# A change to a kernel

A Trainium2 kernel in Tile. Each change is traced through the code before it is run; then its result is given, and at the end why.

## The inputs

The reference program's inputs, by name, type and shape:

~~~text
x: float32 [4, 256, 256]
ctx_2048: float32 [4, 256, 256]
mask_BxS2_bk0: bool [4, 256]
L0_attn_Wq: float32 [256, 2048]
L0_attn_bq: float32 [2048]
L0_attn_Wk: float32 [256, 512]
L0_attn_bk: float32 [512]
L0_attn_Wv: float32 [256, 512]
L0_attn_bv: float32 [512]
L0_attn_Wo: float32 [2048, 256]
L0_attn_bo: float32 [256]
L0_ffn_c_fc: float32 [256, 1024]
L0_ffn_c_proj: float32 [256, 1024]
L1_attn_w_q: float32 [256, 256]
L1_attn_w_k: float32 [256, 256]
L1_attn_w_v: float32 [256, 256]
L1_attn_w_o: float32 [256, 256]
L1_xattn_wq: float32 [256, 256]
L1_xattn_bq: float32 [256]
L1_xattn_wkv: float32 [512, 256]
L1_xattn_bkv: float32 [512]
L1_xattn_wp: float32 [256, 256]
L1_xattn_bp: float32 [256]
L1_ffn_w1: float32 [1024, 256]
L1_ffn_b1: float32 [1024]
L1_ffn_w2: float32 [256, 1024]
L1_ffn_b2: float32 [256]
L2_attn_Wq: float32 [256, 256]
L2_attn_Wk: float32 [64, 256]
L2_attn_Wv: float32 [64, 256]
L2_attn_Wo: float32 [256, 256]
L2_ffn_router_w: float32 [8, 256]
L2_ffn_w1: float32 [8, 256, 64]
L2_ffn_w2: float32 [8, 64, 256]
L2_ffn_w3: float32 [8, 256, 64]
L3_attn_W_in: float32 [256, 1024]
L3_attn_conv_w: float32 [512, 1, 3]
L3_attn_conv_b: float32 [512]
L3_attn_W_x: float32 [512, 160]
L3_attn_W_dt: float32 [128, 512]
L3_attn_b_dt: float32 [512]
L3_attn_A_log: float32 [512, 16]
L3_attn_D: float32 [512]
L3_attn_W_out: float32 [512, 256]
L3_xattn_ln_w: float32 [256]
L3_xattn_ln_b: float32 [256]
L3_xattn_wq: float32 [2048, 256]
L3_xattn_wq_scale: float32 []
L3_xattn_q_in_scale: float32 [256]
L3_xattn_wqx: float32 [2048, 256]
L3_xattn_wqx_scale: float32 []
L3_xattn_qx_in_scale: float32 [256]
L3_xattn_wk: float32 [1024, 256]
L3_xattn_wk_scale: float32 []
L3_xattn_k_in_scale: float32 [256]
L3_xattn_wv: float32 [1024, 256]
L3_xattn_wv_scale: float32 []
L3_xattn_v_in_scale: float32 [256]
L3_xattn_w_kv_x: float32 [2048, 256]
L3_xattn_qln_w: float32 [128]
L3_xattn_qln_b: float32 [128]
L3_xattn_kln_w: float32 [128]
L3_xattn_kln_b: float32 [128]
L3_xattn_qxln_w: float32 [128]
L3_xattn_qxln_b: float32 [128]
L3_xattn_kxln_w: float32 [128]
L3_xattn_kxln_b: float32 [128]
L3_xattn_wproj: float32 [256, 4096]
L3_xattn_proj_w_scale: float32 []
L3_xattn_proj_in_scale: float32 []
L3_xattn_proj_smooth: float32 [4096]
L3_ffn_norm_w: float32 [256]
L3_ffn_router_w: float32 [32, 256]
L3_ffn_w1: float32 [32, 256, 256]
L3_ffn_w2: float32 [32, 128, 256]
L3_ffn_sg: float32 [256, 256]
L3_ffn_su: float32 [256, 256]
L3_ffn_sd: float32 [256, 256]
~~~

## The kernel

This version passes the check below. Parts that the changes do not touch are left out, as marked.

~~~python
import math
from contextlib import ExitStack
import numpy as np
import concourse.bass as bass
import concourse.tile as tile
from concourse import bass_isa, mybir
from concourse.masks import make_identity
from concourse._compat import with_exitstack
F32 = mybir.dt.float32
BF16 = mybir.dt.bfloat16
FP8 = mybir.dt.float8e4
I32 = mybir.dt.int32
U32 = mybir.dt.uint32
U8 = mybir.dt.uint8
AF = mybir.ActivationFunctionType
ALU = mybir.AluOpType
AX = mybir.AxisListType
P = 128
B = 4
S = 256
D = 256
NT = B * S // P
NEG = -1e30
ROUND = 12582912.0
class Kern:
    def __init__(self, tc, ctx, a):
        self.tc, self.nc, self.ctx, self.a = tc, tc.nc, ctx, a
        self.n = 0
        self.flip = 0
        pool = lambda name, **kw: ctx.enter_context(tc.tile_pool(name=name, **kw))
        self.cp = pool("const", bufs=1)
        self.wp = pool("weights", bufs=4)
        self.ps = pool("psum", bufs=1, space=bass.MemoryType.PSUM)
        self.work = None
    def t(self, shape, dtype=F32, tag=None, bufs=None, pool=None):
        self.n += 1
        name = f"{tag or 'c'}_{self.n}"
        kw = {} if bufs is None else {"bufs": bufs}
        return (pool or self.work).tile(list(shape), dtype, tag=tag or name, name=name, **kw)
    def const(self, shape, dtype=F32):
        return self.t(shape, dtype, pool=self.cp)
    def bank(self, tag="mm", dtype=F32):
        n = 512 if dtype == F32 else 1024
        return self.t([P, n], dtype, tag, {"mm": 4, "tr": 2, "acc": 2}[tag], self.ps)
    def wslot(self):
        return Slot(self.t([P, 4096], F32, "w", None, self.wp))
    def load(self, out, in_):
        self.nc.sync.dma_start(out, in_)
    def evict(self, out, in_):
        self.flip ^= 1
        if self.flip:
            self.nc.vector.tensor_copy(out, in_)
        else:
            self.nc.scalar.copy(out, in_)
    def evict_scale(self, out, in_, scale):
        self.flip ^= 1
        if self.flip:
            self.nc.vector.tensor_scalar_mul(out, in_, scale)
        else:
            self.nc.scalar.mul(out, in_, scale)
    def evict_affine(self, out, in_, scale, bias):
        self.flip ^= 1
        if self.flip:
            self.nc.vector.tensor_scalar(out, in_, scale, bias, ALU.mult, ALU.add)
        else:
            self.nc.scalar.activation(out, in_, AF.Identity, bias=bias, scale=scale)
    def rsqrt(self, x, eps, tag="rs"):
        nc, v = self.nc, self.nc.vector
# ... lines 69 to 76 left out
        for _ in range(3):
# ... lines 78 to 81 left out
    def stats(self, mv, x):
        n = x.shape[-1]
        k = -(-n // 512)
        st = self.t([P, k, 6], F32, "bnst", 4)
        for i in range(k):
            self.nc.vector.bn_stats(st[:, i, :], x[:, i * 512 : min(n, (i + 1) * 512)])
        self.nc.vector.bn_aggr(mv, st.rearrange("p k s -> p (k s)"))
    def layernorm(self):
        nc = self.nc
        for h in range(2):
            mv = self.t([P, 4, 2], F32, "lnmv", 2)
            for i in range(4):
                self.stats(mv[:, i, :], self.X[:, 4 * h + i, :])
            r = self.rsqrt(mv[:, :, 1], 1e-5, "ln")
            for i in range(4):
                t = 4 * h + i
                nc.vector.tensor_scalar(
                    self.XN[:, t, :], self.X[:, t, :], mv[:, i, 0:1], r[:, i : i + 1],
                    ALU.subtract, ALU.mult,
                )
    def to_features(self, out, src, evict=None):
        for h in range(2):
            for c in range(2):
                b = self.bank("tr")
                for i in range(4):
                    self.nc.tensor.transpose(
                        b[:, i * P : (i + 1) * P],
                        src[:, 4 * h + i, c * P : (c + 1) * P], self.identf,
                    )
                (evict or (lambda c, o, s: self.evict(o, s)))(
                    c, out[:, c, h * 512 : (h + 1) * 512], b
                )
    def transpose_bf(self, out, blocks):
        b = self.bank("tr", BF16)
        for i, s in enumerate(blocks):
            self.nc.tensor.transpose(b[:, i * P : (i + 1) * P], s, self.identb)
        self.evict(out, b[:, : len(blocks) * P])
    def add_rows(self, t, ps, scale=None):
        x = self.X[:, t, :]
        if scale is None:
            self.nc.vector.tensor_add(x, ps, x)
        else:
            self.nc.vector.scalar_tensor_tensor(x, ps, scale, x, ALU.mult, ALU.add)
    def add_bias(self, bc):
        for t in range(NT):
            self.nc.gpsimd.tensor_tensor(self.X[:, t, :], self.X[:, t, :], bc, ALU.add)
    def to_e4m3fn(self, q, v, tag="q8", bufs=2):
        ve = self.nc.vector
        n = v.shape[1]
        a8 = self.t([P, n], FP8, tag + "a", bufs)
        b8 = self.t([P, n], FP8, tag + "b", bufs)
        c = self.t([P, n], BF16, tag + "c", bufs)
        ve.tensor_scalar(a8, v, 240.0, -240.0, ALU.min, ALU.max, saturate=False)
        ve.tensor_scalar(b8, v, 0.5, None, ALU.mult, saturate=False)
        ve.tensor_scalar(c, b8, 120.0, -120.0, ALU.min, ALU.max)
        ve.tensor_tensor(c, b8, c, ALU.subtract)
        ve.scalar_tensor_tensor(q, c, 2.0, a8, ALU.mult, ALU.add)
# ... lines 139 to 143 left out
        sums = self.t([P, 1], F32, "tsum", 2)
# ... lines 145 to 155 left out
    def round_to(self, out, x, scale, tmp):
        v = self.nc.vector
        v.tensor_scalar(tmp, x, scale, ROUND, ALU.mult, ALU.add)
        v.tensor_scalar_sub(out, tmp, ROUND)
    def row_quant(self, x, num, eps, tag="rq"):
        v = self.nc.vector
        s = self.t([P, 2], F32, tag, 4)
        v.tensor_reduce(s[:, 0:1], x, AX.X, ALU.max, apply_absolute_value=True)
        v.tensor_scalar(s[:, 0:1], s[:, 0:1], 1.0 / num, eps / num, ALU.mult, ALU.max)
        v.reciprocal(s[:, 1:2], s[:, 0:1])
        return s[:, 0:1], s[:, 1:2]
    def setup(self):
        nc, a = self.nc, self.a
        self.X = self.const([P, NT, D])
        self.XN = self.const([P, NT, D])
        self.XNT = self.const([P, 2, B * S])
        self.C = self.const([P, NT, D])
        self.CT = self.const([P, 2, B * S])
        for h in range(2):
            s = slice(4 * h, 4 * h + 4)
            self.load(self.X[:, s, :], a["x"].rearrange("(t p) d -> p t d", p=P)[:, s, :])
        self.identf = self.const([P, P])
        make_identity(nc, self.identf)
        self.identb = self.const([P, P], BF16)
        nc.vector.tensor_copy(self.identb, self.identf)
        self.ones = self.const([P, P])
        nc.vector.memset(self.ones, 1.0)
        zero = self.const([P, P])
        nc.vector.memset(zero, 0.0)
        cm = self.const([P, P])
        nc.gpsimd.affine_select(
            cm, zero, pattern=[[-1, P]], compare_op=ALU.is_ge, fill=NEG, base=0,
            channel_multiplier=1,
        )
        self.causal = self.const([P, P], BF16)
        nc.vector.tensor_copy(self.causal, cm)
        self.sm = {}
        for name in SMALL:
            self.sm[name] = self.const(a[name].shape)
            nc.scalar.dma_start(self.sm[name], a[name])
    def load_ctx(self):
        self.load(self.C, self.a["ctx"].rearrange("(t p) d -> p t d", p=P))
    def exp_rows(self, sc, sums, widths=(S, S), scale=1.0):
        nc = self.nc
        mx = self.t([P, 2], F32, "smx", 4)
        pr = self.t([P, 2, S], F32, "prob", 3)
        if widths[0] == widths[1]:
            nc.vector.tensor_reduce(mx, sc, AX.X, ALU.max, negate=True)
        else:
            for t in range(2):
                nc.vector.tensor_reduce(
                    mx[:, t : t + 1], sc[:, t, : widths[t]], AX.X, ALU.max, negate=True
                )
        if scale != 1.0:
            nc.vector.tensor_scalar_mul(mx, mx, scale)
        for t in range(2):
            w = widths[t]
            nc.scalar.activation(
                pr[:, t, :w], sc[:, t, :w], AF.Exp, bias=mx[:, t : t + 1], scale=scale,
                accum_out=sums[:, t : t + 1],
            )
        return pr
    def probs_T(self, pr, ri):
        nc = self.nc
        dg = self.t([P, 2, P], F32, "diag", 3)
        for t in range(2):
            nc.gpsimd.tensor_scalar(dg[:, t, :], self.identf, ri[:, t : t + 1], 1.0, ALU.mult, ALU.mult)
        tb = self.bank("tr")
# ... lines 224 to 227 left out
        pt = self.t([P, 2, S], F32, "pt", 2)
        self.evict(pt.rearrange("p c s -> p (c s)"), tb)
        return pt
    def out_proj(self, t, o, w):
        nc = self.nc
        b = self.bank("tr")
        for c in range(2):
            nc.tensor.transpose(b[:, c * P : (c + 1) * P], o[:, c * P : (c + 1) * P], self.identf)
        oT = self.t([P, 2 * P], F32, "oT", 2)
        self.evict(oT, b[:, : 2 * P])
        ps = self.bank()
        for c in range(2):
            nc.tensor.matmul(ps[:, :D], oT[:, c * P : (c + 1) * P], w[:, c, :], start=c == 0, stop=c == 1)
        self.add_rows(t, ps[:, :D])
class Slot:
    def __init__(self, tile_):
        self.tile, self.at = tile_, 0
    def take(self, *shape, parts=P):
        n = math.prod(shape)
        v = self.tile[:parts, self.at : self.at + n]
        self.at += n
        assert self.at <= 4096
        if len(shape) == 2:
            v = v.rearrange("p (a b) -> p a b", a=shape[0])
        elif len(shape) == 3:
            v = v.rearrange("p (a b c) -> p a b c", a=shape[0], b=shape[1])
        return v
def rows(ap):
    return ap.rearrange("(c p) m -> p c m", p=P)
def l0_attn(k):
    nc, a = k.nc, k.a
    s0, s1, s2 = k.wslot(), k.wslot(), k.wslot()
    wk, wv = s0.take(2, 512), s0.take(2, 512)
    bv, bo = s0.take(512), s0.take(256)
    wq, wo = s1.take(2, 2048), s2.take(16, 256)
# ... lines 263 to 268 left out
    bq, bk = k.sm["L0_attn_bq"], k.sm["L0_attn_bk"]
# ... lines 270 to 274 left out
    for hf in range(2):
        tk = slice(hf * 512, hf * 512 + 512)
        kt = k.t([P, 4, 512], F32, "kt", 1)
        v = k.t([P, 4, 512], F32, "v", 1)
        ot = k.t([P, 16, 512], F32, "ot", 1)
# ... lines 280 to 290 left out
        for h in range(16):
            g = h // 4
            b = k.bank()
            for c in range(2):
                nc.tensor.matmul(b, wq[:, c, h * P : (h + 1) * P], k.XNT[:, c, tk], start=c == 0, stop=c == 1)
            qt = k.t([P, 512], F32, "qt", 2)
            nc.vector.tensor_scalar(qt, b, bq[:, h : h + 1], scale, ALU.add, ALU.mult)
            for j in range(2):
                attend(k, qt[:, j * S : (j + 1) * S], kt[:, g, j * S : (j + 1) * S],
                       v[:, 2 * j : 2 * j + 2, g * P : (g + 1) * P],
                       lambda o: k.evict(ot[:, h, j * S : (j + 1) * S], o))
        for t in range(4):
            b = k.bank("acc")
            for h in range(16):
                nc.tensor.matmul(b[:, :D], ot[:, h, t * P : (t + 1) * P], wo[:, h, :], start=h == 0, stop=h == 15)
            k.add_rows(4 * hf + t, b[:, :D])
def attend(k, qt, kt, v, done):
    nc = k.nc
    sc = k.bank().rearrange("p (t s) -> p t s", t=2)
    for t in range(2):
        nc.tensor.matmul(sc[:, t, :], qt[:, t * P : (t + 1) * P], kt, start=True, stop=True)
    sm = k.t([P, 2], F32, "ssum", 4)
    pr = k.exp_rows(sc, sm)
    ri = k.t([P, 2], F32, "sinv", 4)
    nc.vector.reciprocal(ri, sm)
    pt = k.probs_T(pr, ri)
    ob = k.bank("acc")
    for c in range(2):
        nc.tensor.matmul(ob[:, :S], v[:, c, :], pt[:, c, :], start=c == 0, stop=c == 1)
    done(ob[:, :S])
def attend_narrow(k, nh, dh, q, kk, v, causal):
    nc = k.nc
    sums = k.t([P, nh, 2], F32, "sums", 2)
    acc = [k.bank("acc") for _ in range(2)]
    blocks = [(0, 0), (0, 1), (1, 1)] if causal else [(0, 0), (0, 1), (1, 0), (1, 1)]
    for h in range(nh):
        sc = k.bank().rearrange("p (t s) -> p t s", t=2)
        qh, kh, vh = q(h), kk(h), v(h)
        widths = (P, S) if causal else (S, S)
        for t in range(2):
            nc.tensor.matmul(sc[:, t, : widths[t]], qh[:, t * P : (t + 1) * P], kh[:, : widths[t]],
                             start=True, stop=not causal)
            if causal:
                nc.tensor.matmul(sc[:, t, t * P : (t + 1) * P], k.identb, k.causal, start=False, stop=True)
        pr = k.exp_rows(sc, sums[:, h, :], widths)
        tb = k.bank("tr")
        for i, (c, t) in enumerate(blocks):
            nc.tensor.transpose(tb[:, i * P : (i + 1) * P], pr[:, t, c * P : (c + 1) * P], k.identf)
        pt = k.t([P, 512], F32, "pt", 3)
        w = len(blocks) * P
        k.evict(pt[:, :w], tb[:, :w])
        for t in range(2):
            use = [(i, c) for i, (c, tt) in enumerate(blocks) if tt == t]
            for n, (i, c) in enumerate(use):
                nc.tensor.matmul(acc[t][:, h * dh : (h + 1) * dh], pt[:, i * P : (i + 1) * P], vh[:, c, :],
                                 start=n == 0, stop=n == len(use) - 1)
    inv = k.t([P, nh, 2], F32, "sinv", 2)
    nc.vector.reciprocal(inv, sums)
    o = k.t([P, 2, nh * dh], F32, "o", 2)
    for t in range(2):
        nc.vector.tensor_tensor(
            o[:, t, :].rearrange("p (h d) -> p h d", d=dh),
            acc[t][:, : nh * dh].rearrange("p (h d) -> p h d", d=dh),
            inv[:, :, t : t + 1].to_broadcast([P, nh, dh]), ALU.mult,
        )
    return o
def l0_xattn(k):
    nc = k.nc
    k.layernorm()
    k.to_features(k.CT, k.C)
    nb = NT * 2
    xn = k.XN.rearrange("p t (c e) -> p (t c) e", e=P)
    cn = k.C.rearrange("p t (c e) -> p (t c) e", e=P)
    sx = k.t([P, nb], F32, "sx", 1)
    sw = k.t([P, nb], F32, "sw", 1)
    am = k.t([P, nb], F32, "am", 1)
    nc.vector.tensor_reduce(sx, xn, AX.X, ALU.max, apply_absolute_value=True)
    nc.vector.tensor_reduce(am, cn, AX.X, ALU.max, apply_absolute_value=True)
    nc.gpsimd.partition_all_reduce(sw, am, channels=P, reduce_op=bass_isa.ReduceOp.max)
    nc.vector.tensor_scalar(sx, sx, 1e-4, 1.0 / 448.0, ALU.max, ALU.mult)
    nc.vector.tensor_scalar(sw, sw, 1e-6, 1.0 / 448.0, ALU.max, ALU.mult)
    qs = []
    for src, s in ((cn, sw), (xn, sx)):
        inv = k.t([P, nb], F32, "inv", 2)
        nc.vector.reciprocal(inv, s)
        q = k.t([P, nb, P], BF16, "q", 2)
        for h in range(4):
            bl = slice(4 * h, 4 * h + 4)
            v = k.t([P, 4 * P], F32, "v", 2)
            nc.vector.tensor_tensor(
                v.rearrange("p (c e) -> p c e", e=P), src[:, bl, :],
                inv[:, bl].unsqueeze(2).to_broadcast([P, 4, P]), ALU.mult,
            )
            k.to_e4m3fn(q[:, bl, :].rearrange("p c e -> p (c e)"), v)
        qt = k.t([P, 2, B * S], BF16, "qt", 2)
        for c in range(2):
            k.transpose_bf(qt[:, c, :], [q[:, 2 * t + c, :] for t in range(NT)])
        qs.append(qt)
    wt, xt = qs
    for t in range(NT):
        b = t // 2
        ps = k.bank().rearrange("p (c n) -> p c n", c=2)
        for c in range(2):
            nc.tensor.matmul(ps[:, c, :], xt[:, c, t * P : (t + 1) * P], wt[:, c, b * S : (b + 1) * S],
                             start=True, stop=True)
        comb = k.t([P, 2, 2], F32, "comb", 2)
        for n in range(2):
            nc.vector.tensor_mul(comb[:, n, :], sx[:, 2 * t : 2 * t + 2],
                                 sw[:, 4 * b + 2 * n : 4 * b + 2 * n + 2])
        for n in range(2):
            for c in range(2):
                x = k.X[:, t, n * P : (n + 1) * P]
                nc.vector.scalar_tensor_tensor(x, ps[:, c, n * P : (n + 1) * P], comb[:, n, c : c + 1], x,
                                               ALU.mult, ALU.add)
def l0_ffn(k):
    nc, a = k.nc, k.a
    s = k.wslot()
    w1, w2 = s.take(2, 1024), s.take(8, 256)
# ... lines 409 to 417 left out
    for t in range(NT):
        h = k.t([P, 1024], F32, "h", 3)
        for n in range(2):
            ps = k.bank()
            for c in range(2):
                nc.tensor.matmul(ps, k.XNT[:, c, t * P : (t + 1) * P], q1[:, c, n * 512 : (n + 1) * 512],
                                 start=c == 0, stop=c == 1)
            nc.vector.tensor_scalar(h[:, n * 512 : (n + 1) * 512], ps, a1, 0.0, ALU.mult, ALU.max)
        nc.scalar.activation(h, h, AF.Square)
        sc, inv = k.row_quant(h, 255.0, 1e-5)
        q = k.t([P, 1024], BF16, "qh", 3)
        k.round_to(q, h, inv, h)
        qt = k.t([P, 1024], BF16, "qht", 3)
        k.transpose_bf(qt, [q[:, c * P : (c + 1) * P] for c in range(8)])
        o = k.t([P, 1], F32, "os", 3)
        nc.vector.tensor_mul(o, sc, a2)
        ps = k.bank("acc")
        for c in range(8):
            nc.tensor.matmul(ps[:, :D], qt[:, c * P : (c + 1) * P], q2[:, c, :], start=c == 0, stop=c == 7)
        k.add_rows(t, ps[:, :D], o)
def l1_attn(k):
    nc, a = k.nc, k.a
    s = k.wslot()
    wq, wk, wv, wo = s.take(2, 512), s.take(2, 512), s.take(2, 256), s.take(2, 256)
    for w, name in ((wq, "wq"), (wk, "wk"), (wv, "wv"), (wo, "wo")):
        k.load(w, rows(a["L1_attn_" + name]))
    k.layernorm()
    k.to_features(k.XNT, k.XN)
    for hf in range(2):
        tk = slice(hf * 512, hf * 512 + 512)
        qt = k.t([P, 4, 512], F32, "qt", 2)
        kt = k.t([P, 4, 512], F32, "kt", 2)
        v = k.t([P, 4, D], F32, "v", 2)
        for g in range(4):
            for w, o, sc in ((wq, qt, 0.25), (wk, kt, 1.0)):
                b = k.bank()
                for c in range(2):
                    nc.tensor.matmul(b, w[:, c, g * P : (g + 1) * P], k.XNT[:, c, tk], start=c == 0, stop=c == 1)
                k.evict_scale(o[:, g, :], b, sc)
        for t in range(4):
            b = k.bank()
            for c in range(2):
                nc.tensor.matmul(b[:, :D], k.XNT[:, c, hf * 512 + t * P : hf * 512 + (t + 1) * P], wv[:, c, :],
                                 start=c == 0, stop=c == 1)
            k.evict(v[:, t, :], b[:, :D])
        for j in range(2):
            o = attend_narrow(
                k, 16, 16, lambda h: head16(qt, h, j), lambda h: head16(kt, h, j),
                lambda h: v[:, 2 * j : 2 * j + 2, h * 16 : (h + 1) * 16], True,
            )
            for t in range(2):
                k.out_proj(4 * hf + 2 * j + t, o[:, t, :], wo)
def head16(x, h, j):
    r = 32 * (h % 4)
    return x[r : r + 16, h // 4, j * S : (j + 1) * S]
def l1_xattn(k):
    nc, a = k.nc, k.a
    s, s2 = k.wslot(), k.wslot()
    wq, wk, wv, wp = s.take(4, 256), s.take(2, 512), s.take(2, 256), s.take(2, 256)
    bv, bp = s2.take(256), s2.take(256)
    for w, name in ((wq, "wq"), (wk, "wk"), (wv, "wv"), (wp, "wp")):
        k.load(w, rows(a["L1_xattn_" + name]))
    k.load(bv, a["L1_xattn_bv"].partition_broadcast(P))
    k.load(bp, a["L1_xattn_bp"].partition_broadcast(P))
    bq, bk = k.sm["L1_xattn_bq"], k.sm["L1_xattn_bk"]
    def qdq(x, tag):
        o = k.t([P, D], F32, tag, 3)
        sc, inv = k.row_quant(x, 127.0, 1e-8 * 127.0)
        k.round_to(o, x, inv, o)
        nc.vector.tensor_scalar_mul(o, o, sc)
        return o
    def turned(out, x):
        b = k.bank("tr")
        for c in range(2):
            nc.tensor.transpose(b[:, c * P : (c + 1) * P], x[:, c * P : (c + 1) * P], k.identf)
        k.evict(out, b[:, : 2 * P].rearrange("p (c n) -> p c n", c=2))
    wqT = k.t([P, 2, 512], F32, "wqT", 1)
    for g in range(4):
        turned(wqT[:, :, g * P : (g + 1) * P], qdq(wq[:, g, :], "wdq"))
    wpT = k.t([P, 2, 256], F32, "wpT", 1)
    for g in range(2):
        turned(wpT[:, :, g * P : (g + 1) * P], qdq(wp[:, g, :], "wdq"))
    k.layernorm()
    for t in range(NT):
        turned(k.XNT[:, :, t * P : (t + 1) * P], qdq(k.XN[:, t, :], "xdq"))
    k.add_bias(bp)
    for hf in range(2):
        tk = slice(hf * 512, hf * 512 + 512)
        qt = k.t([P, 4, 512], F32, "qt", 1)
        kt = k.t([P, 4, 512], F32, "kt", 1)
        v = k.t([P, 4, D], F32, "v", 2)
        for g in range(4):
            for w, src, o, bias, sc in ((wqT, k.XNT, qt, bq, 0.25), (wk, k.CT, kt, bk, 1.0)):
                b = k.bank()
                for c in range(2):
                    nc.tensor.matmul(b, w[:, c, g * P : (g + 1) * P], src[:, c, tk], start=c == 0, stop=c == 1)
                nc.vector.tensor_scalar(o[:, g, :], b, bias[:, g : g + 1], sc, ALU.add, ALU.mult)
        for t in range(4):
            b = k.bank()
            for c in range(2):
                nc.tensor.matmul(b[:, :D], k.CT[:, c, hf * 512 + t * P : hf * 512 + (t + 1) * P], wv[:, c, :],
                                 start=c == 0, stop=c == 1)
            nc.vector.tensor_add(v[:, t, :], b[:, :D], bv)
        for j in range(2):
            o = attend_narrow(
                k, 16, 16, lambda h: head16(qt, h, j), lambda h: head16(kt, h, j),
                lambda h: v[:, 2 * j : 2 * j + 2, h * 16 : (h + 1) * 16], False,
            )
            for t in range(2):
                k.out_proj(4 * hf + 2 * j + t, qdq(o[:, t, :], "odq"), wpT)
def l1_ffn(k):
    nc, a = k.nc, k.a
    s, s2 = k.wslot(), k.wslot()
    w1, w2 = s.take(2, 1024), s.take(8, 256)
    b1, b2 = s2.take(1024), s2.take(256)
    k.load(w1, rows(a["L1_ffn_w1T"]))
    k.load(w2, rows(a["L1_ffn_w2T"]))
    k.load(b1, a["L1_ffn_b1"].partition_broadcast(P))
    k.load(b2, a["L1_ffn_b2"].partition_broadcast(P))
    q1 = k.t([P, 2, 1024], BF16, "q1", 1)
    q2 = k.t([P, 8, 256], BF16, "q2", 1)
    flat = lambda w: w.rearrange("p c m -> p (c m)")
    a1 = k.ternary(flat(q1), flat(w1), 1e-8)
    a2 = k.ternary(flat(q2), flat(w2), 1e-8)
    k.layernorm()
    k.add_bias(b2)
    def quant(x, n, tag):
        mv = k.t([P, 2], F32, "qmv", 4)
        k.stats(mv, x)
        r = k.rsqrt(mv[:, 1:2], 1e-5, "q")
        y = k.t([P, n], F32, tag + "y", 2)
        nc.vector.tensor_scalar(y, x, mv[:, 0:1], r, ALU.subtract, ALU.mult)
        sc, inv = k.row_quant(y, 127.0, 1e-5)
        q = k.t([P, n], BF16, tag + "q", 2)
        k.round_to(q, y, inv, y)
        qt = k.t([P, n], BF16, tag + "t", 2)
        k.transpose_bf(qt, [q[:, c * P : (c + 1) * P] for c in range(n // P)])
        return qt, sc
    for t in range(NT):
        qt, sc = quant(k.XN[:, t, :], D, "a")
        o = k.t([P, 2], F32, "os", 3)
        nc.vector.tensor_mul(o[:, 0:1], sc, a1)
        h = k.t([P, 1024], F32, "h", 2)
        for n in range(2):
            ns = slice(n * 512, (n + 1) * 512)
            ps = k.bank()
            for c in range(2):
                nc.tensor.matmul(ps, qt[:, c * P : (c + 1) * P], q1[:, c, ns], start=c == 0, stop=c == 1)
            nc.vector.scalar_tensor_tensor(h[:, ns], ps, o[:, 0:1], b1[:, ns], ALU.mult, ALU.add)
        nc.scalar.activation(h, h, AF.Gelu)
        qt, sc = quant(h, 1024, "b")
        nc.vector.tensor_mul(o[:, 1:2], sc, a2)
        ps = k.bank("acc")
        for c in range(8):
            nc.tensor.matmul(ps[:, :D], qt[:, c * P : (c + 1) * P], q2[:, c, :], start=c == 0, stop=c == 7)
        k.add_rows(t, ps[:, :D], o[:, 1:2])
def l2_attn(k):
    nc, a = k.nc, k.a
    s = k.wslot()
    wq, wk, wv, wo = s.take(2, 1024), s.take(2, 256), s.take(2, 64), s.take(2, 256)
    for w, name in ((wq, "wq"), (wk, "wk"), (wv, "wv"), (wo, "wo")):
        k.load(w, rows(a["L2_attn_" + name]))
    k.layernorm()
    k.to_features(k.XNT, k.XN)
    for hf in range(2):
        tk = slice(hf * 512, hf * 512 + 512)
        qt = k.t([P, 8, 512], F32, "qt", 1)
        kt = k.t([P, 2, 512], F32, "kt", 2)
        v = k.t([P, 4, 64], F32, "v", 2)
        for w, o, n, sc in ((wq, qt, 8, 1.0 / math.sqrt(8.0)), (wk, kt, 2, 1.0)):
            for i in range(n):
                b = k.bank()
                for c in range(2):
                    nc.tensor.matmul(b, w[:, c, i * P : (i + 1) * P], k.XNT[:, c, tk], start=c == 0, stop=c == 1)
                k.evict_scale(o[:, i, :], b, sc)
        for t in range(4):
            b = k.bank()
            for c in range(2):
                nc.tensor.matmul(b[:, :64], k.XNT[:, c, hf * 512 + t * P : hf * 512 + (t + 1) * P], wv[:, c, :],
                                 start=c == 0, stop=c == 1)
            k.evict(v[:, t, :], b[:, :64])
        for j in range(2):
            js = slice(j * S, (j + 1) * S)
            def q(h):
                g = h // 4
                r = 32 * (g % 4)
                return qt[r : r + 8, (g // 4) * 4 + h % 4, js]
            def kk(h):
                g = h // 4
                r = 32 * (g % 4)
                return kt[r : r + 8, g // 4, js]
            vv = lambda h: v[:, 2 * j : 2 * j + 2, (h // 4) * 8 : (h // 4 + 1) * 8]
            o = attend_narrow(k, 32, 8, q, kk, vv, True)
            for t in range(2):
                k.out_proj(4 * hf + 2 * j + t, o[:, t, :], wo)
def l2_xattn(k):
    nc, a = k.nc, k.a
    mrow = k.t([1, B * S // 4], I32, "mrow", 1)
    k.load(mrow, a["mask"].rearrange("(o n) -> o n", o=1))
    mall = k.t([P, B * S // 4], I32, "mall", 1)
    k.load(mall, a["mask"].partition_broadcast(P))
    bias = k.t([1, B * S], F32, "bias", 1)
    nc.vector.tensor_scalar(bias, mrow.bitcast(U8), -NEG, NEG, ALU.mult, ALU.add)
    valid = k.t([P, B], F32, "valid", 1)
    nc.vector.tensor_reduce(valid, mall.bitcast(U8).rearrange("p (b s) -> p b s", b=B), AX.X, ALU.max)
    k.layernorm()
    k.to_features(k.XNT, k.XN)
    for b in range(B):
        bs = slice(b * S, (b + 1) * S)
        sc = k.bank().rearrange("p (t s) -> p t s", t=2)
        for t in range(2):
            ts_ = slice(b * S + t * P, b * S + (t + 1) * P)
            for c in range(2):
                nc.tensor.matmul(sc[:, t, :], k.XNT[:, c, ts_], k.CT[:, c, bs], start=c == 0, stop=False)
            nc.tensor.matmul(sc[:, t, :], k.ones[0:1, :], bias[:, bs], start=False, stop=True)
        sm = k.t([P, 2], F32, "ssum", 2)
        pr = k.exp_rows(sc, sm, scale=1.0 / 16.0)
        ri = k.t([P, 2], F32, "sinv", 2)
        nc.vector.reciprocal(ri, sm)
        nc.vector.tensor_scalar_mul(ri, ri, valid[:, b : b + 1])
        pt = k.probs_T(pr, ri)
        for t in range(2):
            o = k.bank("acc")
            for c in range(2):
                nc.tensor.matmul(o[:, :D], pt[:, c, t * P : (t + 1) * P], k.C[:, 2 * b + c, :],
                                 start=c == 0, stop=c == 1)
            k.add_rows(2 * b + t, o[:, :D])
# ... lines 645 to 661 left out
    nc.gpsimd.iota(it, pattern=[[1, n]], base=0, channel_multiplier=0)
# ... lines 663 to 673 left out
def router(k, w, n):
    nc = k.nc
    b = k.bank()
    for t in range(NT):
        for c in range(2):
            nc.tensor.matmul(b[:, t * n : (t + 1) * n], k.XNT[:, c, t * P : (t + 1) * P], w[:, c, :],
                             start=c == 0, stop=c == 1)
    lg = k.t([P, NT, n], F32, "logits", 1)
    k.evict(lg, b[:, : NT * n].rearrange("p (t n) -> p t n", n=n))
    return lg
# ... lines 684 to 686 left out
    w1, w3, w2, rw = s.take(2, 512), s.take(2, 512), s.take(4, 256), s.take(2, 8)
# ... lines 688 to 696 left out
    w1, w3, w2 = cast
# ... lines 698 to 703 left out
    for hf in range(2):
        tk = slice(hf * 512, hf * 512 + 512)
# ... lines 706 to 765 left out
        ps = k.bank()
# ... lines 767 to 770 left out
        ps = k.bank()
# ... lines 772 to 787 left out
        nc.scalar.activation(flat(e), flat(e), AF.Exp, scale=-1.0)
# ... lines 789 to 826 left out
def l3_xattn(k):
# ... lines 828 to 840 left out
        sc = sm[n + "_in_scale"]
        inv = k.t([P, 2], F32, "isc", 2)
# ... lines 843 to 862 left out
    for hg in range(4):
        sa, sb = k.wslot(), k.wslot()
        wq, wqx, wk, wv = sa.take(2, 512), sa.take(2, 512), sa.take(2, 256), sa.take(2, 256)
# ... lines 866 to 875 left out
        for b in range(B):
# ... lines 877 to 879 left out
            for t in range(2):
                ts_ = slice(b * S + t * P, b * S + (t + 1) * P)
                def product(ps, src, w):
                    for c in range(2):
                        nc.tensor.matmul(ps, src[:, c, ts_], w[:, c, :], start=c == 0, stop=c == 1)
# ... lines 885 to 932 left out
            for t in range(2):
# ... lines 934 to 937 left out
                k.add_rows(2 * b + t, ps[:, :D], psc)
def fp8_of(k, out, x, inv, scale):
    v = k.nc.vector
    n = x.shape[1]
# ... lines 942 to 948 left out
    k.to_e4m3fn(q, y, bufs=1)
    k.nc.scalar.mul(out, q, scale)
def l3_ffn(k):
# ... lines 952 to 957 left out
    nw = k.sm["L3_ffn_norm_w"]
# ... lines 959 to 970 left out
    def hidden(act, wg, wu):
        for hf in range(2):
            tk = slice(hf * 512, hf * 512 + 512)
            pg, pu = k.bank(), k.bank()
            for ps, w in ((pg, wg), (pu, wu)):
                for c in range(2):
                    nc.tensor.matmul(ps, w[:, c, :], k.XNT[:, c, tk], start=c == 0, stop=c == 1)
            sl = k.t([P, 512], F32, "silu", 3)
            nc.scalar.activation(sl, pg, AF.Silu)
            v.tensor_mul(act[:, tk], pu, sl)
# ... lines 981 to 984 left out
    for t in range(NT):
        ps = k.bank("acc")
        for c in range(2):
            nc.tensor.matmul(ps[:, :D], act[c][:, t * P : (t + 1) * P], sd[:, c, :], start=c == 0, stop=c == 1)
        k.add_rows(t, ps[:, :D])
    for q in range(8):
        s = k.wslot()
        w1 = s.take(4, 2, 256)
        w2 = s.take(4, 256)
        es = slice(4 * q, 4 * q + 4)
        k.load(w1, a["L3_ffn_w1"][es].rearrange("e (c p) m -> p e c m", p=P))
        k.load(w2, a["L3_ffn_w2"][es].rearrange("e p m -> p e m"))
        for i in range(4):
            e = 4 * q + i
            act = k.t([P, B * S], F32, "act", 3)
            hidden(act, w1[:, i, :, :P], w1[:, i, :, P:])
            for t in range(NT):
                ps = k.bank("acc")
                nc.tensor.matmul(ps[:, :D], act[:, t * P : (t + 1) * P], w2[:, i, :], start=True, stop=True)
                k.add_rows(t, ps[:, :D], g[:, t, e : e + 1])
BLOCKS = [
    l0_attn, l0_xattn, l0_ffn, l1_attn, l1_xattn, l1_ffn,
    l2_attn, l2_xattn, l2_ffn, l3_attn, l3_xattn, l3_ffn,
]
@with_exitstack
def decoder(ctx: ExitStack, tc: tile.TileContext, a, out, blocks=None):
    k = Kern(tc, ctx, a)
    k.setup()
    for f in BLOCKS if blocks is None else blocks:
        with tc.tile_pool(name=f.__name__, bufs=1) as work:
            k.work = work
            f(k)
    for h in range(2):
        s = slice(4 * h, 4 * h + 4)
        k.load(out.rearrange("(t p) d -> p t d", p=P)[:, s, :], k.X[:, s, :])
def _columns(v, n):
    return v.reshape(-1, n).T
def _spread(w, groups, heads, dh, stride=32):
    w = w.reshape(w.shape[0], groups, heads, dh)
    o = np.zeros((w.shape[0], groups, P // stride, stride), w.dtype)
    o[:, :, :heads, :dh] = w
    return o.reshape(w.shape[0], groups * P)
SMALL = [
    "L0_attn_bq", "L0_attn_bk", "L1_xattn_bq", "L1_xattn_bk",
# ... lines 1029 to 1059 left out
    wq = i["L2_attn_Wq"].T.reshape(D, 2, 4, 4, 8).transpose(0, 1, 3, 2, 4)
# ... lines 1061 to 1088 left out
def build(arrays, blocks=None):
    import concourse.bacc as bacc
    nc = bacc.Bacc("TRN2", target_bir_lowering=False, num_devices=1)
    aps = {}
    for name, v in arrays.items():
        aps[name] = nc.dram_tensor(
            f"in_{name}_dram", v.shape, mybir.dt.from_np(v.dtype), kind="ExternalInput"
        ).ap()
    out = nc.dram_tensor("out_0_dram", (B * S, D), F32, kind="ExternalOutput").ap()
    with tile.TileContext(nc) as tc:
        decoder(tc, aps, out, blocks)
    return nc
def kernel(**inputs):
    from concourse.bass_utils import run_bass_kernel_spmd
    arrays = {n: np.ascontiguousarray(v) for n, v in layout({n: np.asarray(v) for n, v in inputs.items()}).items()}
    nc = build(arrays)
    r = run_bass_kernel_spmd(nc, [{f"in_{n}_dram": v for n, v in arrays.items()}], core_ids=[0])
    return r.results[0]["out_0_dram"].reshape(B, S, D)
~~~

## The check

Each version is built for the chip and then run in the instruction-level simulator with its race detector on. The run must end, and the outputs must be finite and agree with the reference within bounds. A version can fail by a data race, a semaphore race, a deadlock, NaN or inf, wrong values, a read of memory that it has not written, or a refusal by the build. The simulator fills memory that was never written with NaN and refuses most reads of bytes that still belong to an earlier tile. Tile gives a tile its slot at its first write; tiles of one tag take their slots in the order in which the code first writes them, while other ready work may be reordered; a deadlock over slots is found when the kernel is built.

## Change 1, to the kernel above

~~~diff
--- before.py
+++ after.py
@@ -30,7 +30,7 @@
         pool = lambda name, **kw: ctx.enter_context(tc.tile_pool(name=name, **kw))
         self.cp = pool("const", bufs=1)
         self.wp = pool("weights", bufs=4)
-        self.ps = pool("psum", bufs=1, space=bass.MemoryType.PSUM)
+        self.ps = None
         self.work = None
     def t(self, shape, dtype=F32, tag=None, bufs=None, pool=None):
         self.n += 1
@@ -41,7 +41,12 @@
         return self.t(shape, dtype, pool=self.cp)
     def bank(self, tag="mm", dtype=F32):
         n = 512 if dtype == F32 else 1024
+        if self.paired and tag != "acc":
+            return self.pair(dtype)[:, 0, :]
         return self.t([P, n], dtype, tag, {"mm": 4, "tr": 2, "acc": 2}[tag], self.ps)
+    def pair(self, dtype=F32):
+        n = 512 if dtype == F32 else 1024
+        return self.t([P, 2, n], dtype, "pair", 3, self.ps)
     def wslot(self):
         return Slot(self.t([P, 4096], F32, "w", None, self.wp))
     def load(self, out, in_):
@@ -180,15 +185,18 @@
         nc.vector.tensor_copy(self.identb, self.identf)
         self.ones = self.const([P, P])
         nc.vector.memset(self.ones, 1.0)
-        zero = self.const([P, P])
-        nc.vector.memset(zero, 0.0)
-        cm = self.const([P, P])
-        nc.gpsimd.affine_select(
-            cm, zero, pattern=[[-1, P]], compare_op=ALU.is_ge, fill=NEG, base=0,
-            channel_multiplier=1,
-        )
         self.causal = self.const([P, P], BF16)
-        nc.vector.tensor_copy(self.causal, cm)
+        self.causalT = self.const([P, P], BF16)
+        with self.tc.tile_pool(name="setup", bufs=1) as sp:
+            zero = self.t([P, P], pool=sp)
+            nc.vector.memset(zero, 0.0)
+            for o, sign in ((self.causal, 1), (self.causalT, -1)):
+                m = self.t([P, P], pool=sp)
+                nc.gpsimd.affine_select(
+                    m, zero, pattern=[[-sign, P]], compare_op=ALU.is_ge, fill=NEG, base=0,
+                    channel_multiplier=sign,
+                )
+                nc.vector.tensor_copy(o, m)
         self.sm = {}
         for name in SMALL:
             self.sm[name] = self.const(a[name].shape)
@@ -318,42 +326,133 @@
     for c in range(2):
         nc.tensor.matmul(ob[:, :S], v[:, c, :], pt[:, c, :], start=c == 0, stop=c == 1)
     done(ob[:, :S])
-def attend_narrow(k, nh, dh, q, kk, v, causal):
-    nc = k.nc
-    sums = k.t([P, nh, 2], F32, "sums", 2)
-    acc = [k.bank("acc") for _ in range(2)]
-    blocks = [(0, 0), (0, 1), (1, 1)] if causal else [(0, 0), (0, 1), (1, 0), (1, 1)]
-    for h in range(nh):
-        sc = k.bank().rearrange("p (t s) -> p t s", t=2)
-        qh, kh, vh = q(h), kk(h), v(h)
-        widths = (P, S) if causal else (S, S)
+class Narrow:
+    def __init__(self, k, n4, dh, share, causal, heads):
+        self.k, self.n4, self.dh, self.share, self.causal, self.heads = k, n4, dh, share, causal, heads
+        nc = k.nc
+        self.one = k.t([P, 1], F32, "onec", 1)
+        nc.vector.tensor_reduce(
+            self.one, k.identf.rearrange("p (j r) -> p j r", r=32)[:, :, dh], AX.X, ALU.add
+        )
+        self.mt = k.t([P, 2, n4, P], F32, "mt", 1)
+        nc.gpsimd.memset(self.mt, 0.0)
+        nkv = 4 * n4 // share
+        self.v = []
+        for n in range(2):
+            v = k.t([P, 4, nkv, 32], F32, f"vp{n}", 1)
+            nc.gpsimd.memset(v, 0.0)
+            nc.gpsimd.memset(v[:, :, :, dh : dh + 1], 1.0)
+            self.v.append(v)
+    def mask(self, pairs, m, second):
+        if self.causal:
+            for j in range(4):
+                for at in (0, second):
+                    self.k.nc.tensor.matmul(pairs[j // 2][:, j % 2, at : at + P], self.k.identb, m,
+                                            start=at == 0, stop=False, skip_group_check=True)
+    def maxima(self, qt, kt):
+        k, nc = self.k, self.k.nc
+        mt = self.mt
+        for i in range(self.n4):
+            pr = [k.pair() for _ in range(2)]
+            self.mask(pr, k.causal, 3 * P)
+            pr = [p.rearrange("p h (t s) -> p h t s", t=2) for p in pr]
+            for t in range(2):
+                w = P if self.causal and t == 0 else S
+                for j in range(4):
+                    r = slice(32 * j, 32 * j + self.dh)
+                    nc.tensor.matmul(pr[j // 2][:, j % 2, t, :w], qt[r, i, t * P : (t + 1) * P],
+                                     kt[r, i // self.share, :w], start=t == 0 and not self.causal, stop=t == 1,
+                                     skip_group_check=True)
+            for p in range(2):
+                for t in range(2):
+                    w = P if self.causal and t == 0 else S
+                    c = mt[:, t, i, :].rearrange("p (j r) -> p j r", r=32)[:, 2 * p : 2 * p + 2, self.dh]
+                    nc.vector.tensor_reduce(c, pr[p][:, :, t, :w], AX.X, ALU.max, negate=True)
+            yield
+    def queries(self, qt):
+        k, nc = self.k, self.k.nc
+        mt = self.mt
+        qa = k.t([P, self.n4, S], F32, "qa", 2)
+        for g in range(self.n4 // 4):
+            b = k.pair().rearrange("p b (i s) -> p (b i) s", i=2)
+            for i in range(4):
+                for t in range(2):
+                    nc.tensor.transpose(b[:, i, t * P : (t + 1) * P], mt[:, t, 4 * g + i, :], k.identf)
+            for h in range(2):
+                s = slice(4 * g + 2 * h, 4 * g + 2 * h + 2)
+                nc.vector.tensor_tensor(qa[:, s, :], b[:, 2 * h : 2 * h + 2, :], qt[:, s, :], ALU.add)
+        return qa
+    def outputs(self, qa, kt, v, ot):
+        k, nc = self.k, self.k.nc
+        dh = self.dh
+        for i in range(self.n4):
+            st = [k.pair() for _ in range(2)]
+            g = i // self.share
+            w1 = P if self.causal else S
+            self.mask(st, k.causalT, 2 * P)
+            for c in range(2):
+                w = S if c == 0 else w1
+                for j in range(4):
+                    r = slice(32 * j, 32 * j + dh + 1)
+                    nc.tensor.matmul(st[j // 2][:, j % 2, c * S : c * S + w], kt[r, g, c * P : (c + 1) * P],
+                                     qa[r, i, S - w :], start=c == 0 and not self.causal, stop=c == 1,
+                                     skip_group_check=True)
+            pt = []
+            for p in range(2):
+                o = k.t([P, 2, S + w1], F32, "pt", 3)
+                nc.scalar.activation(o, st[p][:, :, : S + w1], AF.Exp)
+                pt.append(o)
+            if i % 2 == 0:
+                acc = k.bank("acc").rearrange("p (i s) -> p i s", i=2)
+            for c in range(2):
+                w = S if c == 0 else w1
+                for j in range(4):
+                    hd = 4 * g + j
+                    nc.tensor.matmul(acc[32 * j : 32 * j + 32, i % 2, S - w :], v[:, c, hd, :],
+                                     pt[j // 2][:, j % 2, c * S : c * S + w], start=c == 0, stop=c == 1,
+                                     skip_group_check=True)
+            if i % 2:
+                k.evict(ot[:, i - 1 : i + 1, :], acc)
+            yield
+    def rows(self, ot):
+        k, nc = self.k, self.k.nc
+        dh, n4 = self.dh, self.n4
+        o = k.t([P, 2, 4 * n4 * dh], F32, "o", 2)
         for t in range(2):
-            nc.tensor.matmul(sc[:, t, : widths[t]], qh[:, t * P : (t + 1) * P], kh[:, : widths[t]],
-                             start=True, stop=not causal)
-            if causal:
-                nc.tensor.matmul(sc[:, t, t * P : (t + 1) * P], k.identb, k.causal, start=False, stop=True)
-        pr = k.exp_rows(sc, sums[:, h, :], widths)
-        tb = k.bank("tr")
-        for i, (c, t) in enumerate(blocks):
-            nc.tensor.transpose(tb[:, i * P : (i + 1) * P], pr[:, t, c * P : (c + 1) * P], k.identf)
-        pt = k.t([P, 512], F32, "pt", 3)
-        w = len(blocks) * P
-        k.evict(pt[:, :w], tb[:, :w])
-        for t in range(2):
-            use = [(i, c) for i, (c, tt) in enumerate(blocks) if tt == t]
-            for n, (i, c) in enumerate(use):
-                nc.tensor.matmul(acc[t][:, h * dh : (h + 1) * dh], pt[:, i * P : (i + 1) * P], vh[:, c, :],
-                                 start=n == 0, stop=n == len(use) - 1)
-    inv = k.t([P, nh, 2], F32, "sinv", 2)
-    nc.vector.reciprocal(inv, sums)
-    o = k.t([P, 2, nh * dh], F32, "o", 2)
-    for t in range(2):
-        nc.vector.tensor_tensor(
-            o[:, t, :].rearrange("p (h d) -> p h d", d=dh),
-            acc[t][:, : nh * dh].rearrange("p (h d) -> p h d", d=dh),
-            inv[:, :, t : t + 1].to_broadcast([P, nh, dh]), ALU.mult,
-        )
-    return o
+            for g in range(n4 // 4):
+                b = k.bank("tr")
+                for i in range(4):
+                    nc.tensor.transpose(b[:, i * P : (i + 1) * P], ot[:, 4 * g + i, t * P : (t + 1) * P], k.identf)
+                b = b.rearrange("p (i j r) -> p i j r", i=4, j=4)
+                inv = k.t([P, 4, 4], F32, "sinv", 4)
+                nc.vector.reciprocal(inv, b[:, :, :, dh])
+                nc.vector.tensor_tensor(
+                    self.heads(o[:, t, :], g), b[:, :, :, :dh],
+                    inv.unsqueeze(3).to_broadcast([P, 4, 4, dh]), ALU.mult,
+                )
+        return o
+    def run(self, batches, project, done):
+        k = self.k
+        last = None
+        for n in batches + [None]:
+            new = None if n is None else project(n)
+            a = iter(()) if n is None else self.maxima(*new[:2])
+            if last is None:
+                b = iter(())
+            else:
+                m, (qt, kt, v) = last
+                ot = k.t([P, self.n4, S], F32, "ot", 8 // self.n4)
+                b = self.outputs(self.queries(qt), kt, v, ot)
+            for _ in range(self.n4):
+                next(a, None)
+                next(b, None)
+            for _ in a:
+                pass
+            for _ in b:
+                pass
+            if last is not None:
+                done(m, self.rows(ot))
+            last = None if n is None else (n, new)
 def l0_xattn(k):
     nc = k.nc
     k.layernorm()
@@ -443,33 +542,38 @@
         k.load(w, rows(a["L1_attn_" + name]))
     k.layernorm()
     k.to_features(k.XNT, k.XN)
-    for hf in range(2):
-        tk = slice(hf * 512, hf * 512 + 512)
-        qt = k.t([P, 4, 512], F32, "qt", 2)
-        kt = k.t([P, 4, 512], F32, "kt", 2)
-        v = k.t([P, 4, D], F32, "v", 2)
-        for g in range(4):
-            for w, o, sc in ((wq, qt, 0.25), (wk, kt, 1.0)):
+    nw = Narrow(k, 4, 16, 1, True, lambda o, g: o.rearrange("p (i j d) -> p i j d", i=4, j=4))
+    half = {}
+    def project(n):
+        hf, j = n // 2, n % 2
+        if j == 0:
+            tk = slice(hf * 512, hf * 512 + 512)
+            qt = k.t([P, 4, 512], F32, "qt", 2)
+            kt = k.t([P, 4, 512], F32, "kt", 2)
+            v = nw.v[hf]
+            for g in range(4):
                 b = k.bank()
                 for c in range(2):
-                    nc.tensor.matmul(b, w[:, c, g * P : (g + 1) * P], k.XNT[:, c, tk], start=c == 0, stop=c == 1)
-                k.evict_scale(o[:, g, :], b, sc)
-        for t in range(4):
-            b = k.bank()
-            for c in range(2):
-                nc.tensor.matmul(b[:, :D], k.XNT[:, c, hf * 512 + t * P : hf * 512 + (t + 1) * P], wv[:, c, :],
-                                 start=c == 0, stop=c == 1)
-            k.evict(v[:, t, :], b[:, :D])
-        for j in range(2):
-            o = attend_narrow(
-                k, 16, 16, lambda h: head16(qt, h, j), lambda h: head16(kt, h, j),
-                lambda h: v[:, 2 * j : 2 * j + 2, h * 16 : (h + 1) * 16], True,
-            )
-            for t in range(2):
-                k.out_proj(4 * hf + 2 * j + t, o[:, t, :], wo)
-def head16(x, h, j):
-    r = 32 * (h % 4)
-    return x[r : r + 16, h // 4, j * S : (j + 1) * S]
+                    nc.tensor.matmul(b, wq[:, c, g * P : (g + 1) * P], k.XNT[:, c, tk], start=c == 0, stop=c == 1)
+                k.evict_scale(qt[:, g, :], b, 0.25)
+                b = k.bank()
+                for c in range(2):
+                    nc.tensor.matmul(b, wk[:, c, g * P : (g + 1) * P], k.XNT[:, c, tk], start=c == 0, stop=c == 1)
+                k.evict_affine(kt[:, g, :], b, 1.0, nw.one)
+            for t in range(4):
+                b = k.bank()
+                for c in range(2):
+                    nc.tensor.matmul(b[:, :D], k.XNT[:, c, hf * 512 + t * P : hf * 512 + (t + 1) * P], wv[:, c, :],
+                                     start=c == 0, stop=c == 1)
+                k.evict(v[:, t, :, :16], b[:, :D].rearrange("p (h d) -> p h d", d=16))
+            half[hf] = qt, kt, v
+        qt, kt, v = half[hf]
+        js = slice(j * S, (j + 1) * S)
+        return qt[:, :, js], kt[:, :, js], v[:, 2 * j : 2 * j + 2]
+    def done(n, o):
+        for t in range(2):
+            k.out_proj(2 * n + t, o[:, t, :], wo)
+    nw.run(list(range(B)), project, done)
 def l1_xattn(k):
     nc, a = k.nc, k.a
     s, s2 = k.wslot(), k.wslot()
@@ -499,32 +603,40 @@
         turned(wpT[:, :, g * P : (g + 1) * P], qdq(wp[:, g, :], "wdq"))
     k.layernorm()
     for t in range(NT):
-        turned(k.XNT[:, :, t * P : (t + 1) * P], qdq(k.XN[:, t, :], "xdq"))
+        turned(k.XNT[:, :, t * P : (t + 1) * P], qdq(k.XN[:, t, :], "wdq"))
     k.add_bias(bp)
-    for hf in range(2):
-        tk = slice(hf * 512, hf * 512 + 512)
-        qt = k.t([P, 4, 512], F32, "qt", 1)
-        kt = k.t([P, 4, 512], F32, "kt", 1)
-        v = k.t([P, 4, D], F32, "v", 2)
-        for g in range(4):
-            for w, src, o, bias, sc in ((wqT, k.XNT, qt, bq, 0.25), (wk, k.CT, kt, bk, 1.0)):
+    nw = Narrow(k, 4, 16, 1, False, lambda o, g: o.rearrange("p (i j d) -> p i j d", i=4, j=4))
+    bk1 = k.t([P, 4], F32, "bk1", 1)
+    nc.vector.tensor_scalar_add(bk1, bk, nw.one)
+    half = {}
+    def project(n):
+        hf, j = n // 2, n % 2
+        if j == 0:
+            tk = slice(hf * 512, hf * 512 + 512)
+            qt = k.t([P, 4, 512], F32, "qt", 2)
+            kt = k.t([P, 4, 512], F32, "kt", 2)
+            v = nw.v[hf]
+            for g in range(4):
+                for w, src, o, bias, sc in ((wqT, k.XNT, qt, bq, 0.25), (wk, k.CT, kt, bk1, 1.0)):
+                    b = k.bank()
+                    for c in range(2):
+                        nc.tensor.matmul(b, w[:, c, g * P : (g + 1) * P], src[:, c, tk], start=c == 0, stop=c == 1)
+                    nc.vector.tensor_scalar(o[:, g, :], b, bias[:, g : g + 1], sc, ALU.add, ALU.mult)
+            for t in range(4):
                 b = k.bank()
                 for c in range(2):
-                    nc.tensor.matmul(b, w[:, c, g * P : (g + 1) * P], src[:, c, tk], start=c == 0, stop=c == 1)
-                nc.vector.tensor_scalar(o[:, g, :], b, bias[:, g : g + 1], sc, ALU.add, ALU.mult)
-        for t in range(4):
-            b = k.bank()
-            for c in range(2):
-                nc.tensor.matmul(b[:, :D], k.CT[:, c, hf * 512 + t * P : hf * 512 + (t + 1) * P], wv[:, c, :],
-                                 start=c == 0, stop=c == 1)
-            nc.vector.tensor_add(v[:, t, :], b[:, :D], bv)
-        for j in range(2):
-            o = attend_narrow(
-                k, 16, 16, lambda h: head16(qt, h, j), lambda h: head16(kt, h, j),
-                lambda h: v[:, 2 * j : 2 * j + 2, h * 16 : (h + 1) * 16], False,
-            )
-            for t in range(2):
-                k.out_proj(4 * hf + 2 * j + t, qdq(o[:, t, :], "odq"), wpT)
+                    nc.tensor.matmul(b[:, :D], k.CT[:, c, hf * 512 + t * P : hf * 512 + (t + 1) * P], wv[:, c, :],
+                                     start=c == 0, stop=c == 1)
+                per = lambda x: x.rearrange("p (h d) -> p h d", d=16)
+                nc.vector.tensor_add(v[:, t, :, :16], per(b[:, :D]), per(bv))
+            half[hf] = qt, kt, v
+        qt, kt, v = half[hf]
+        js = slice(j * S, (j + 1) * S)
+        return qt[:, :, js], kt[:, :, js], v[:, 2 * j : 2 * j + 2]
+    def done(n, o):
+        for t in range(2):
+            k.out_proj(2 * n + t, qdq(o[:, t, :], "wdq"), wpT)
+    nw.run(list(range(B)), project, done)
 def l1_ffn(k):
     nc, a = k.nc, k.a
     s, s2 = k.wslot(), k.wslot()
@@ -579,37 +691,39 @@
         k.load(w, rows(a["L2_attn_" + name]))
     k.layernorm()
     k.to_features(k.XNT, k.XN)
-    for hf in range(2):
-        tk = slice(hf * 512, hf * 512 + 512)
-        qt = k.t([P, 8, 512], F32, "qt", 1)
-        kt = k.t([P, 2, 512], F32, "kt", 2)
-        v = k.t([P, 4, 64], F32, "v", 2)
-        for w, o, n, sc in ((wq, qt, 8, 1.0 / math.sqrt(8.0)), (wk, kt, 2, 1.0)):
-            for i in range(n):
+    nw = Narrow(k, 8, 8, 4, True, lambda o, g: o.rearrange("p (g j i d) -> p g i j d", g=2, j=4, i=4)[:, g])
+    half = {}
+    def project(n):
+        hf, j = n // 2, n % 2
+        if j == 0:
+            tk = slice(hf * 512, hf * 512 + 512)
+            qt = k.t([P, 8, 512], F32, "qt", 2)
+            kt = k.t([P, 2, 512], F32, "kt", 2)
+            v = nw.v[hf]
+            for i in range(8):
                 b = k.bank()
                 for c in range(2):
-                    nc.tensor.matmul(b, w[:, c, i * P : (i + 1) * P], k.XNT[:, c, tk], start=c == 0, stop=c == 1)
-                k.evict_scale(o[:, i, :], b, sc)
-        for t in range(4):
-            b = k.bank()
-            for c in range(2):
-                nc.tensor.matmul(b[:, :64], k.XNT[:, c, hf * 512 + t * P : hf * 512 + (t + 1) * P], wv[:, c, :],
-                                 start=c == 0, stop=c == 1)
-            k.evict(v[:, t, :], b[:, :64])
-        for j in range(2):
-            js = slice(j * S, (j + 1) * S)
-            def q(h):
-                g = h // 4
-                r = 32 * (g % 4)
-                return qt[r : r + 8, (g // 4) * 4 + h % 4, js]
-            def kk(h):
-                g = h // 4
-                r = 32 * (g % 4)
-                return kt[r : r + 8, g // 4, js]
-            vv = lambda h: v[:, 2 * j : 2 * j + 2, (h // 4) * 8 : (h // 4 + 1) * 8]
-            o = attend_narrow(k, 32, 8, q, kk, vv, True)
-            for t in range(2):
-                k.out_proj(4 * hf + 2 * j + t, o[:, t, :], wo)
+                    nc.tensor.matmul(b, wq[:, c, i * P : (i + 1) * P], k.XNT[:, c, tk], start=c == 0, stop=c == 1)
+                k.evict_scale(qt[:, i, :], b, 1.0 / math.sqrt(8.0))
+            for i in range(2):
+                b = k.bank()
+                for c in range(2):
+                    nc.tensor.matmul(b, wk[:, c, i * P : (i + 1) * P], k.XNT[:, c, tk], start=c == 0, stop=c == 1)
+                k.evict_affine(kt[:, i, :], b, 1.0, nw.one)
+            for t in range(4):
+                b = k.bank()
+                for c in range(2):
+                    nc.tensor.matmul(b[:, :64], k.XNT[:, c, hf * 512 + t * P : hf * 512 + (t + 1) * P], wv[:, c, :],
+                                     start=c == 0, stop=c == 1)
+                k.evict(v[:, t, :, :8], b[:, :64].rearrange("p (h d) -> p h d", d=8))
+            half[hf] = qt, kt, v
+        qt, kt, v = half[hf]
+        js = slice(j * S, (j + 1) * S)
+        return qt[:, :, js], kt[:, :, js], v[:, 2 * j : 2 * j + 2]
+    def done(n, o):
+        for t in range(2):
+            k.out_proj(2 * n + t, o[:, t, :], wo)
+    nw.run(list(range(B)), project, done)
 def l2_xattn(k):
     nc, a = k.nc, k.a
     mrow = k.t([1, B * S // 4], I32, "mrow", 1)
@@ -1006,13 +1120,16 @@
     l0_attn, l0_xattn, l0_ffn, l1_attn, l1_xattn, l1_ffn,
     l2_attn, l2_xattn, l2_ffn, l3_attn, l3_xattn, l3_ffn,
 ]
+PAIRED = (l1_attn, l1_xattn, l2_attn)
 @with_exitstack
 def decoder(ctx: ExitStack, tc: tile.TileContext, a, out, blocks=None):
     k = Kern(tc, ctx, a)
     k.setup()
     for f in BLOCKS if blocks is None else blocks:
-        with tc.tile_pool(name=f.__name__, bufs=1) as work:
-            k.work = work
+        with tc.tile_pool(name=f.__name__, bufs=1) as work, tc.tile_pool(
+            name=f.__name__ + "_psum", bufs=1, space=bass.MemoryType.PSUM
+        ) as ps:
+            k.work, k.ps, k.paired = work, ps, f in PAIRED
             f(k)
     for h in range(2):
         s = slice(4 * h, 4 * h + 4)
~~~

### Trace

1. The diff, in order.
   - `self.ps` becomes None and is set per block in `decoder`.
   - `bank` returns half of a `pair` (`[P, 2, 512]`, tag "pair", 3 bufs) when `paired` and the tag is not "acc".
   - `setup` moves `zero` and the masks to a short pool and adds `causalT`.
   - `attend_narrow` is replaced by class `Narrow`: `one`, `mt`, two `vp` tiles, and the generators `maxima` and `outputs`.
   - `l1_attn`, `l1_xattn` and `l2_attn` use it; `xdq` and `odq` become `wdq`.
   - `decoder` opens a PSUM pool per block.

2. PSUM space. A pair is 2·512·4 = 4096 B, two banks; three make 6, and two "acc" make 8. An unpaired block has 4+2+2 = 8. `setup` makes no bank, and `k.ps, k.paired` are set before `f(k)`. This fits exactly.

3. Bits in `maxima`, causal. Is a score added to something stale? Each head j has its own bank, `pr[j // 2][:, j % 2]`. The mask at 0 has `start=at == 0`, clearing that bank's bits and writing columns 0–127; the mask at 384 has start False and meets clear bits, so it overwrites. Score t=0 (w=128) adds onto 0–127. Score t=1 covers 256–511: 256–383 overwrites, 384–511 adds. The reduces read 0–127 and 256–511. Columns 128–255 are never read. The clear bits decide, as the Trainium skill states for a bank's zero region.

4. `maxima`, non-causal: t=0 starts columns 0–255, t=1 without start overwrites 256–511. Four row tiles (32j) go to four different banks, so within one trip no two row tiles share one. No collision among them.

5. `outputs`, causal. Keys are on partitions: c=0 fills 0–255 for queries 0–255, with the mask at 0–127; c=1 has w=128, queries 128–255, columns 256–383, with the mask at `2 * P` = 256. Exp reads `: S + w1` = 384, all written. `causalT` uses pattern +1 and multiplier −1, keeping 0 where query ≥ key. That is the right triangle.

6. The augmented row. `one` sums `identf[p, 32j+dh]` over j: 1 where p % 32 == dh. K rows at 32j+dh become 0+1, since `_spread` fills from `np.zeros`. `mt` is zero except column 32j+dh, holding −max from `negate=True`; its transpose puts −max in row 32j+dh of `qa`, where `qt` is 0. Over `dh + 1` rows the product is s − max. In `l1_xattn`, zero weight rows quantize to 0 (the scale has a floor) and `bk1 = bk + one`. The bias padding lies in `layout`, left out; no printed line puts anything else there.

7. AV product. `v[:, c, hd, :]` is [128, 32] with a 1.0 at dh, so all 32 rows of quadrant j are written, with the row sum at dh. Does `start=c == 0` of i=1 destroy i=0 in the same bank? It clears bits, not data, only in quadrant 32j, and the i=0 group has already issued both of its matmuls. c=1 adds to columns 128–255, whose bits c=0 set. Column tiles of one bank on disjoint partitions are allowed to coincide. `evict` then reads fully written bytes.

8. Head order. L1: i=h//4, j=h%4, `hd=4*i+j`, output (i j d). L2: i=(kv//4)·4+h%4, j=kv%4; `g=i//4`, `hd=4g+j`=kv. The output view "(g j i d)" gives h=(4g+j)·4+i = 4kv+h%4. Both agree with the removed accessors: L1 with `head16`, L2 with `q`, `kk` and `vv`.

9. Lifetimes in `run`. Is `mt`, with one buffer, overwritten before its transposes? `maxima(...)` is lazy; `self.queries(qt)` is evaluated while building `b`, before the first `next(a)`. Batch 1's transposes therefore precede batch 2's reduces in program order, and Tile orders the WAR. At n=2 `project` writes new `qt`/`kt` while batch 1 still needs half 0: two buffers, and `nw.v[1]` is separate. At the last trip n is None, `a` is empty and `b` drains.

10. Slots. Written order, first joint trip: pr0, pr1, st0, then st1 takes pr0's slot, free after its reduces. The next pr0 takes pr1's, the next pr1 takes st0's after its Exp. Each release depends only on earlier instructions. `pt` with 3: the third trip waits on AV products already issued. `ot` in L2 has 1 buffer; `rows` reads it before the next `outputs`. "acc" is closed every two trips, and `out_proj` draws from "pair" after `b` has ended. No cycle appears.

11. SBUF. `l1_xattn`: wqT 4096, wpT 2048, mt 4096, vp 16384, qt 16384, kt 16384, qa 8192, ot 8192, pt 3·4096 = 12288, o 4096, wdq 3072, oT 2048: 97280 B. `l2_attn`: mt 8192, vp 8192, qt 32768, kt 8192, qa 16384, ot 8192, pt 9216, o 4096, oT 2048: also 97280 B. Fixed: five 8192 tiles, 65536 weights, 1792 of matrices: 108288 B. Together 205568 B against about 212992 B; roughly 7 KB remains for `SMALL` and statistics. Sizes of `SMALL` are not printed, so the total cannot be closed, but the entries seen are per-partition columns of tens of bytes.

12. Legality. `rows` has one PSUM input plus SBUF `inv`; `queries` likewise; GpSimd touches only SBUF. Reduces and Exp read across two banks, which the Trainium skill lists as possible on trn2. Operand starts are 0/32/64/96, with output partition 32j as the column tile; the skill demands exactly that match. `qa[r, i, S - w :]` and `kt[r, …]` both start at 32j.

13. PSUM neighbours. All matmuls into a pair precede its readers, and each bank belongs to one tile, so Tile's bank tracking orders engine against engine. The full-array mask and a row tile do meet in one bank on TensorE, as `identb` met row-tiled scores in the removed loop; here program order puts the mask first, and its sum feeds the later add.

14. Forecast. Nothing followed led to a failure. The riskiest new access is the unstarted write into a bank shared by mask and scores, closed by `start=at == 0` on the first matmul of each bank. What remains open is SBUF headroom with `SMALL` unseen and the builder's acceptance of four column tiles. A pass is expected.

Verdict before the run: it passes the check (chance of passing: 75 in 100).

### Result

The version passed the check. It also gave the right result on a Trainium2 chip.

## Why change 1 passed

A near version was refused by the build:

~~~text
ValueError: Not enough space for pool "l2_attn" with 114.65625 kb per partition, max_allocated=0 in MemoryType.SB. There was 100 kb per partition left
  Pool allocated at kernel.py:1130
  line 1222, in kernel: nc = build(arrays)
  line 1217, in build: decoder(tc, aps, out, blocks)
~~~

From that version to this one (the hunks that bear on the fault; 3 others are left out):

~~~diff
--- before.py
+++ after.py
@@ -186,13 +186,16 @@
         self.ones = self.const([P, P])
         nc.vector.memset(self.ones, 1.0)
-        zero = self.const([P, P])
-        nc.vector.memset(zero, 0.0)
-        cm = self.const([P, P])
-        nc.gpsimd.affine_select(
-            cm, zero, pattern=[[-1, P]], compare_op=ALU.is_ge, fill=NEG, base=0,
-            channel_multiplier=1,
-        )
         self.causal = self.const([P, P], BF16)
-        nc.vector.tensor_copy(self.causal, cm)
+        self.causalT = self.const([P, P], BF16)
+        with self.tc.tile_pool(name="setup", bufs=1) as sp:
+            zero = self.t([P, P], pool=sp)
+            nc.vector.memset(zero, 0.0)
+            for o, sign in ((self.causal, 1), (self.causalT, -1)):
+                m = self.t([P, P], pool=sp)
+                nc.gpsimd.affine_select(
+                    m, zero, pattern=[[-sign, P]], compare_op=ALU.is_ge, fill=NEG, base=0,
+                    channel_multiplier=sign,
+                )
+                nc.vector.tensor_copy(o, m)
         self.sm = {}
         for name in SMALL:
@@ -332,9 +335,6 @@
             self.one, k.identf.rearrange("p (j r) -> p j r", r=32)[:, :, dh], AX.X, ALU.add
         )
-        self.mt = []
-        for n in range(2):
-            m = k.t([P, 2, n4, P], F32, f"mt{n}", 1)
-            nc.gpsimd.memset(m, 0.0)
-            self.mt.append(m)
+        self.mt = k.t([P, 2, n4, P], F32, "mt", 1)
+        nc.gpsimd.memset(self.mt, 0.0)
         nkv = 4 * n4 // share
         self.v = []
@@ -393,14 +396,10 @@
                     r = slice(32 * j, 32 * j + dh + 1)
                     nc.tensor.matmul(st[j // 2][:, j % 2, c * S : c * S + w], kt[r, g, c * P : (c + 1) * P],
-                                     qa[r, i, S - w :], start=c == 0, stop=c == 1, skip_group_check=True)
+                                     qa[r, i, S - w :], start=c == 0 and not self.causal, stop=c == 1,
+                                     skip_group_check=True)
             pt = []
             for p in range(2):
-                o = k.t([P, 2, S + w1], F32, "pt", 4 if self.causal else 3)
+                o = k.t([P, 2, S + w1], F32, "pt", 3)
                 nc.scalar.activation(o, st[p][:, :, : S + w1], AF.Exp)
-                if self.causal:
-                    for b in range(2):
-                        z = o[:, :, b * S : b * S + P]
-                        nc.gpsimd.affine_select(z, z, pattern=[[0, 2], [1, P]], compare_op=ALU.is_ge, fill=0.0,
-                                                base=0, channel_multiplier=-1)
                 pt.append(o)
             if i % 2 == 0:
@@ -438,11 +437,11 @@
         for n in batches + [None]:
             new = None if n is None else project(n)
-            a = iter(()) if n is None else self.maxima(n, *new[:2])
+            a = iter(()) if n is None else self.maxima(*new[:2])
             if last is None:
                 b = iter(())
             else:
                 m, (qt, kt, v) = last
-                ot = k.t([P, self.n4, S], F32, "ot", 2)
-                b = self.outputs(self.queries(m, qt), kt, v, ot)
+                ot = k.t([P, self.n4, S], F32, "ot", 8 // self.n4)
+                b = self.outputs(self.queries(qt), kt, v, ot)
             for _ in range(self.n4):
                 next(a, None)
~~~

The tight place is SBUF in `l2_attn`. The near version was refused: its pool needed 114.65625 kb and 100 kb was left. Three lines differ inside that pool:

- One `mt` instead of two saves 8192 B, since `[P, 2, n4, P]` in F32 with `n4` = 8 is 2·8·128·4.
- `"ot", 8 // self.n4` gives one buffer instead of two and saves 8192 B.
- `"pt", 3` instead of 4 saves one `[P, 2, 384]` tile, 3072 B.

Together that is 19456 B, or 19 kb, leaving 95.65625 kb. The printed large tiles of `l2_attn` add up to 97280 B, exactly 95 kb, so 672 B remain for small tiles.

The `setup` pool also takes `zero` and `cm` out of the constants (1024 B). `causalT` adds 256 B, so about 0.75 kb more is free. This alone could not have helped; the pool cuts decide.

The rule, that a pool must fit in what earlier pools leave, comes from the message.

The single buffers stay correct. `self.queries(qt)` runs before the first `next(a)`, so `mt` is transposed before the next reduces. `rows` reads `ot` before the next `outputs` writes it. The mask moved from GpSimd into PSUM, so `pt` no longer passes through `affine_select`.

The trace in hindsight. The forecast was right. Step 10 is loose on `pt`: at two tiles a trip, three buffers make the second trip wait already, likewise on products issued before it. Step 11 decided it: its 97280 B for `l2_attn` matches the message less 19 kb, apart from 672 B of small tiles. It left the total open because the sizes of `SMALL` are not printed; the message supplies that, with 100 kb left even before the constants shrank. Step 9 closed the single `mt` and step 10 the single `ot`. The last step named the unstarted PSUM write as riskiest, whereas the near run shows space was nearest the limit. The result settles its doubts on headroom and on the four column tiles, and the chip run was right too. Step 6 rested partly on `layout`, left out, for the zero bias padding.

To carry over. When a rewrite of an attention block adds padded or double-buffered tiles, add up that block's pool in bytes, buffers included, against what the constants and weights leave. For each buffer cut to one, find the line that reads the old contents before the next write.
